# A change to a kernel

A Trainium2 kernel in raw Bass. Each change is traced through the code before it is run; then its result is given, and at the end why.

## The inputs

From the reference program:

~~~python
kernel_name = 'mk_sandwich_d1_jaxref_r8_e9c993'
~~~

The reference program's inputs, by name, type and shape:

~~~text
L0_attn_x: float32 [16, 512, 128]
L0_attn_wq_lat: float32 [128, 32]
L0_attn_wk_lat: float32 [128, 32]
L0_attn_wv_lat: float32 [128, 32]
L0_attn_wq_heads: float32 [32, 128]
L0_attn_wk_heads: float32 [32, 128]
L0_attn_wv_heads: float32 [32, 128]
L0_attn_w_proj: float32 [128, 128]
L0_attn_b_proj: float32 [128]
L0_ffn_Ws1: float32 [128, 512]
L0_ffn_bs1: float32 [512]
L0_ffn_Ws2: float32 [256, 128]
L0_ffn_bs2: float32 [128]
L0_ffn_We1: float32 [12, 128, 768]
L0_ffn_be1: float32 [12, 768]
L0_ffn_We2: float32 [12, 384, 128]
L0_ffn_be2: float32 [12, 128]
L0_ffn_Wr: float32 [128, 12]
L0_ffn_br: float32 [12]
~~~

## The kernel

This version passes the check below. Parts that the changes do not touch are left out, as marked.

~~~python
from contextlib import ExitStack
import concourse.bass as bass
from concourse import mybir
ALU = mybir.AluOpType
ACT = mybir.ActivationFunctionType
AX = mybir.AxisListType.X
F32 = mybir.dt.float32
BF16 = mybir.dt.bfloat16
I32 = mybir.dt.int32
P = 128
B, T, C = 16, 512, 128
NT = T // P
# ... lines 13 to 15 left out
E, HS, HR = 12, 256, 384
TAU = 1.5
EPS = 1e-5
MASKED = -1e30
RT = 2 * P
# ... lines 21 to 28 stand in the diff
QK_ROWS = HD * SLOTS
PARTS = tuple(16 * (Q_SLOTS.count(n) + K_SLOTS.count(n)) for n in range(3))
ROWS = P // 2
M_ROWS = slice(ROWS - 3, ROWS)
ROOM = B * T + RT
EXTRA = ROUTED - 2 * B * T // RT
BLANKS = (EXTRA + E) * RT // P
CHUNKS = HR // P
# ... lines 37 to 43 stand in the diff
    engine.wait_ge(sem, value)
    engine.sem_inc(passed, 1)
def ge(engine, sem, value):
    if not (isinstance(value, int) and value <= 0):
        engine.wait_ge(sem, value)
FIRST, LAST = -2, QUADS + 1
UNITS = 5
# ... lines 51 to 59 left out
EARLY = 2
LATE = 8
TWO_ONES = 1.0 + 16256.0 / 2 ** 23
BLANK_ROWS = 8
# ... lines 64 to 95 left out
def newton(pool, passed, sem, done, y, v, t):
    for _ in range(NEWTON):
# ... lines 98 to 104 left out
        done = done + 4
# ... lines 106 to 108 left out
def build(nc, a, out):
    with ExitStack() as ctx:
        def sb(name, shape, dt=F32):
            return ctx.enter_context(nc.sbuf_tensor(name, shape, dt))
        def sem(name):
            return ctx.enter_context(nc.semaphore(name))
# ... lines 115 to 117 left out
        ident = sb("ident", [P, P])
# ... lines 119 to 127 left out
        row_area = sb("row_area", [P, 2 * NT * ROW])
# ... lines 129 to 134 left out
        quad_area = sb("quad_area", [P, 6 * 1024])
# ... lines 136 to 140 left out
        blank = row_area[:, :].rearrange("p (r c) -> p r c", c=ROW)
        blank_tag = sb("blank_tag", [P, BLANKS])
# ... lines 143 to 148 left out
        iota_i = early[:, 12 * TILES:12 * TILES + ROUTED + E].bitcast(I32)
        tag_i = early[:, 12 * TILES + ROUTED + E:12 * TILES + ROUTED + E + BLANKS + 2 * TILES + E].bitcast(I32)
        pT = pT_area[:, :].rearrange("p (a n t) -> p a n t", a=2, n=5)
# ... lines 152 to 158 stand in the diff
        used = 6144
        def table(n):
            nonlocal used
            used += n
            assert used <= TILES * C
            return v_flat[:, used - n:used]
        def by_expert(t):
            return t.rearrange("p (t e) -> p t e", e=E)
        logit, lowest, masked, place = (by_expert(table(R * E)) for _ in range(4))
        onehot = table(2 * R * E).rearrange("p (k t e) -> p k t e", k=2, e=E)
        chosen = table(2 * R * E).rearrange("p (k t e) -> p k t e", k=2, e=E)
        both = table(R * E // 2).bitcast(BF16)
        counted = table(E // 2).bitcast(BF16)
        newly = table(E)
# ... lines 173 to 178 stand in the diff
        we1 = pT_area[:, 0:E * 2 * HR]
        maxima = sb("maxima", [P, 2, 2, 2, 16])
        m_neg = sb("m_neg", [P, 2, 16])
        m_rest = sb("m_rest", [P, 2, 16])
        m_part = sb("m_part", [P, 2, 2, 3, 8], BF16)
        mT_sb = sb("mT_sb", [48, 2, P], BF16)
# ... lines 185 to 194 stand in the diff
        xsT, ysT = (quad_area[:, at:at + 2 * RT].rearrange("p (a t) -> p a t", a=2) for at in (2048, 3072))
        ys = quad_area[:, 4096:4096 + 2 * RT].rearrange("p (a h c) -> p a h c", a=2, h=2)
        w1_cur = quad_area[:, 6 * 1024 - 4 * HR:].rearrange("p (a x) -> p a x", a=2)
# ... lines 198 to 209 left out
        before = sb("before", [P, P])
# ... lines 211 to 219 left out
        iota_f = sb("iota_f", [P, ROUTED + E])
        kept = split_area[:, E * HR:5 * 1024]
        etile = kept[0:1, 0:ROUTED].bitcast(I32)
        atile = kept[0:1, ROUTED:2 * ROUTED].bitcast(I32)
        rooms = sb("rooms", [P, E])
        pad_rows = kept[:, 2 * ROUTED + E:2 * ROUTED + 2 * E]
# ... lines 226 to 231 stand in the diff
        picked = area(0, 6).rearrange("p (a t k c) -> p a t k c", a=3, k=2, c=C)
        final = area(7, 2).rearrange("p (a t c) -> p a t c", a=2, c=C)
        root3 = area(9)[:, 0:9 * R].rearrange("p (a k t) -> p a k t", a=3, k=3)
        mv3 = area(9)[:, 9 * R:15 * R].rearrange("p (a t k) -> p a t k", a=3, k=2)
        rstd3 = area(9)[:, 15 * R:18 * R].rearrange("p (a t) -> p a t", a=3)
        shift = area(9)[:, 18 * R:21 * R].rearrange("p (a t) -> p a t", a=3)
# ... lines 238 to 246 stand in the diff
        s_x = [sem(f"x_loaded{n}") for n in range(len(X_LOADS))]; s_w = sem("w_loaded")
        s_const = sem("const_ready"); s_pstep = sem("pool_step")
# ... lines 249 to 262 left out
        s_passed = sem("waits_passed")
        s_zset = sem("zeros_set"); s_zero = sem("rows_zeroed")
        s_w2 = sem("small_weights_loaded"); s_be = sem("b_split"); s_bew = sem("b_stored")
        s_beT = sem("be_turned"); s_beTsb = sem("be_columns_ready"); s_bes = sem("be_columns_stored")
# ... lines 267 to 274 stand in the diff
        s_rt = sem("routing_step"); s_pref = sem("prefixes_done"); s_exw = sem("exp_of_difference")
        s_tagged = sem("rows_tagged"); s_idx = sem("slots_staged"); s_scat = [sem(f"rows_scattered{n}") for n in range(2)]
        s_cset = sem("counts_cleared"); s_table = sem("table_step"); s_tsum = sem("table_sums"); s_pad = sem("rows_padded")
        s_xs = [sem(f"xs_loaded{n}") for n in range(4)]
# ... lines 279 to 296 stand in the diff
        def quad_steps(engine, step):
            for g in range(FIRST, 4):
                step(g, g)
            with engine.Fori(1, B - EARLY) as it:
                for q in range(4):
                    step(4 + q, 4 * it + q)
# ... lines 303 to 333 left out
        def pad(engine, experts):
            engine.wait_ge(s_table, TABLE_STEPS)
            engine.wait_ge(s_zero, 16 * (BLANKS // BLANK_ROWS))
            for e in experts:
                row = engine.value_load(pad_row[0:1, e:e + 1], min_val=0, max_val=E * ROOM - RT)
                at = E * ROOM + (EXTRA + e) * RT
# ... lines 340 to 342 left out
        def _(sp):
# ... lines 344 to 389 left out
            def step(gs, g):
                if 0 <= gs - BLANK_FROM < BLANKS // BLANK_ROWS:
                    i = gs - BLANK_FROM
                    sp.wait_ge(s_zset, i + 1)
                    at = E * ROOM + BLANK_ROWS * i * P
                    sp.dma_start(xs_dram[at:at + BLANK_ROWS * P].rearrange("(r p) c -> p r c", p=P), blank).then_inc(s_zero, 16)
                if gs == 1:
                    sp.wait_ge(s_bew, 32)
                    sp.dma_start(bias_rows[:], b2_dram).then_inc(s_w2, 16)
                if 0 <= gs and gs + 3 < QUADS:
                    if gs > 0:
                        wait_apart(sp, s_st, UNITS * g, s_passed)
                    if gs == 1:
                        sp.wait_ge(s_first_st[1], sum(PARTS))
                    elif gs % 4 == 1:
                        for n in range(3):
                            wait_apart(sp, s_parts[n], PARTS[n] // 4 * (g - 1), s_passed)
                    load_quad((gs + 3) % 4, g + 3)
                if present("max_rows", gs):
                    slot = (gs + 1) % 4
                    sp.wait_ge(s_mT, g + 2)
                    for rg in range(2):
                        sp.dma_start(qk[ROWS * rg + M_ROWS.start:ROWS * rg + M_ROWS.stop, slot, 0].rearrange("p r (q t) -> p (r q) t", t=P),
                                     mT_sb[24 * rg:24 * rg + 24, (gs + 1) % 2, :]).then_inc(s_m[slot], 16)
                q = gs % 4
                if q and projects(gs):
                    heads_at = 4 * (g - q) + EARLY * HEADS
                    if q == 1:
                        wait_apart(sp, s_p1, g - q + 2, s_passed)
                        store_late(heads_at, 0, 0)
                    elif q == 2:
                        wait_apart(sp, s_split, 3 * (g - q) + 4, s_passed)
                        store_late(heads_at, 0, 1)
                        wait_apart(sp, s_p1, g - q + 4, s_passed)
                        store_late(heads_at, 1, 0)
                    else:
                        wait_apart(sp, s_split, 3 * (g - q) + 6, s_passed)
                        store_late(heads_at, 0, 2)
                elif q == 0 and projects(gs - 4):
                    wait_apart(sp, s_split, 3 * g, s_passed)
                    store_late(4 * g + (EARLY - 1) * HEADS, 1, 1)
                    store_late(4 * g + (EARLY - 1) * HEADS, 1, 2)
# ... lines 432 to 436 left out
                             a["L0_ffn_We2"][e].rearrange("(k p) d -> p k d", p=P)).then_inc(s_we, 16)
            for e in range(E):
# ... lines 439 to 459 stand in the diff
            def load_rows(ring, j, row):
                e = sp.value_load(etile[0:1, bass.ds(j, 1)], min_val=0, max_val=E - 1)
                sp.dma_start(xs[:, ring % 4], xs_dram[bass.ds(row, RT), :].rearrange("(h p) c -> p h c", p=P)).then_inc(s_xs[ring % 4], 16)
                sp.dma_start(be_cur[:, ring], beT_dram[bass.ds(e, 1)].rearrange("e p k -> p (e k)")).then_inc(s_xs[ring % 4], 16)
            firsts = [find_rows(j) for j in range(3)]
            sp.wait_ge(s_pad, 16 * E)
            for par in range(2):
                sp.wait_ge(s_scat[par], 8 * R * B)
# ... lines 468 to 470 left out
            def expert_tile(ns, n):
                if ns + 3 < ROUTED:
                    row = find_rows(n + 3)
# ... lines 474 to 479 stand in the diff
                sp.wait_ge(s_yst[par], 32 * ROUTED // 2)
            def pick(n):
                for h in range(2):
                    at = 2 * (R * n + NT * h) * P
                    sp.dma_start(picked[:, n % 3, NT * h:NT * h + NT].rearrange("p t k c -> p t (k c)"),
                                 ys_dram[at:at + 2 * NT * P].rearrange("(t p k) c -> p t (k c)", p=P, k=2)).then_inc(s_pick[n % 3], 16)
            for n in range(3):
                pick(n)
            for n in range(PAIRS + 2):
                if n + 3 < PAIRS:
                    sp.wait_ge(s_sum, n + 1)
# ... lines 491 to 497 left out
        def _(pool):
# ... lines 499 to 536 left out
            pool.tensor_copy(ident_bf[:], ident[:]).then_inc(s_const, 1)
            def blank_rows(i):
                if i == 0:
# ... lines 540 to 547 stand in the diff
            def split_maxima(gs, g):
                buf, done = gs % 2, 4 * (g + 2)
# ... lines 550 to 552 left out
                wait_apart(pool, s_neg, g + 3, s_passed)
                pool.tensor_copy(part_at[0], neg).then_inc(s_msplit, 1)
                wait_apart(pool, s_msplit, done + 1, s_passed)
                pool.tensor_tensor(left, neg, part_at[0], ALU.subtract).then_inc(s_msplit, 1)
                wait_apart(pool, s_msplit, done + 2, s_passed)
                pool.tensor_copy(part_at[1], left).then_inc(s_msplit, 1)
                wait_apart(pool, s_msplit, done + 3, s_passed)
                pool.tensor_tensor(part_at[2], left, part_at[1], ALU.subtract).then_inc(s_msplit, 1)
            def split_rows(gs, g, k):
# ... lines 562 to 567 left out
                done = 3 * first + 2 * i
                left = rest[:, 0, s, :]
                if what == 0:
                    pool.wait_ge(s_p1, first + 2 * s + 2)
                    ge(pool, s_split, done)
                    ins = pool.tensor_tensor(left, left, part[:, 0, s, 0, :], ALU.subtract)
                elif what == 1:
# ... lines 575 to 579 left out
                    ins = pool.tensor_copy(part[:, 0, s, 1, :], left)
                else:
# ... lines 582 to 584 left out
                    ins = pool.tensor_tensor(part[:, 0, s, 2, :], left, part[:, 0, s, 1, :], ALU.subtract)
                ins.then_inc(s_split, 2)
            def step(gs, g):
                if 0 <= gs - BLANK_FROM < BLANKS // BLANK_ROWS:
                    blank_rows(gs - BLANK_FROM)
                for n in range(UNITS):
                    if n == UNITS - 1 and present("max", gs):
                        split_maxima(gs, g)
                    if 0 <= gs < QUADS:
                        wait_apart(pool, s_exp, UNITS * g + n + 1, s_passed)
                        unit = pT[:, gs % 2, n]
                        if n in (0, 2):
                            masked = mask(unit.rearrange("p (k t) -> p k t", k=2)[:, :, 0:P], 2)
                        elif n in (1, 3):
                            mask(unit.rearrange("p (k t) -> p k t", k=2)[:, :, 0:P], 2)
                            masked = mask(unit.rearrange("p (k t) -> p k t", k=2)[:, :, 3 * P:], 2)
                        else:
                            masked = mask(unit.rearrange("p (i t) -> p i t", i=4)[:, :, 0:P], 4)
                        masked.then_inc(s_masked, 1)
                    if n in (1, 2) and projects(gs):
                        split_rows(gs, g, n - 1)
                if not 0 <= gs + 1 < QUADS:
                    return
                if gs < 0:
                    pool.wait_ge(s_vsb, 1)
                elif gs == NT - 1:
                    pool.wait_ge(s_vsb, B)
                ge(pool, s_pv, NT * (g - 2))
                q = (gs + 1) % 4
                if isinstance(g, int):
                    first = 4 * ((g + 1) // 4)
                    src = v_all[:, first:first + 4, 32 * q:32 * q + 32]
                else:
                    src = v_all[:, bass.ds(g + 1 - q, 4), 32 * q:32 * q + 32]
                pool.tensor_copy(v_cur[:, q, :, :, QUAD_AT[q % 2]:QUAD_AT[q % 2] + HD], src.rearrange("p t (h d) -> p t h d", d=HD)).then_inc(s_vcur, 1)
            quad_steps(pool, step)
# ... lines 621 to 641 stand in the diff
                    for h in range(2):
                        at = bass.IndirectOffsetOnAxis(ap=place_cur[:, (ns - 2) % 4, h:h + 1], axis=0)
                        pool.indirect_dma_start(ys_dram, at, ys[:, ns % 2, h, :], None).then_inc(s_yst[ns % 2], 16)
            expert_steps(pool, expert_tile)
            for n in range(PAIRS):
                ring = n % 3
# ... lines 648 to 650 left out
        def _(act):
# ... lines 652 to 654 left out
            act.activation(latT[:], ps[0:LAT, 0, 0:3 * P].rearrange("p (n c) -> p n c", n=3), ACT.Copy).then_inc(s_latT_sb, 1)
            act.wait_ge(s_wmul, 1)
            act.activation(w_qkv[:, 0, :], ps[:, 1, 0:C], ACT.Copy, scale=float(HD) ** -0.5)
            act.activation(w_qkv[:, 1:3, :], ps[:, 1, C:3 * C].rearrange("p (n c) -> p n c", n=2), ACT.Copy).then_inc(s_wsb, 1)
            def keep_xT(b):
                act.wait_ge(s_xT, b + 1)
                act.activation(y_flat[:, T * b:T * b + T], ps[:, xT_bank(b), :], ACT.Copy).then_inc(s_xT_sb, 1)
            def keep_v(b):
                act.wait_ge(s_vp, b + 1)
                act.activation(v_all[:, NT * b:NT * b + NT, :], ps[:, v_bank(b), :].rearrange("p (t c) -> p t c", c=C),
                               ACT.Copy).then_inc(s_vsb, 1)
# ... lines 666 to 673 left out
            def normal_rows(b):
                rows_of_batch_ready(act, b)
                for t in range(NT // 2 if b in SHARED_ROWS else 0, NT):
                    at = NT * b + t
# ... lines 678 to 708 left out
            def step(gs, g):
                for n in range(UNITS):
                    b = late_batch(gs, n)
                    if b is not None:
                        if b + 1 < B:
                            normal_rows(b + 1)
                        keep_xT(b)
                        keep_v(b - 1)
                    if gs == -1 and n == UNITS - 1:
                        keep_v(B - 1)
                    if 0 <= gs < QUADS:
                        act.wait_ge(s_st, UNITS * g + n + 1)
                        if gs == 0 and n == 0:
                            act.wait_ge(s_bew, 32)
                        if gs >= 2:
                            act.wait_ge(s_pv, NT * (g - 2) + LAST_READ[n] + 1)
                        bank = pair_at(gs, "exp", n)
                        act.activation(pT[:, gs % 2, n, :], ps[:, bank:bank + 2, :].rearrange("p a b -> p (a b)"),
                                       ACT.Exp).then_inc(s_exp, 1)
                    if n == 0 and present("turn_back", gs):
                        pair = (gs - 3) // 2 % 2
                        act.wait_ge(s_pv, NT * (g - 1))
                        ge(act, s_tb, g - 5)
                        act.activation(outT[:, pair, :], ps[:, PV_BANKS[pair], :], ACT.Copy).then_inc(s_outT, 2)
                    if n == 1 and present("max_rows", gs):
                        act.wait_ge(s_tm, g + 2)
                        if gs - 1 >= 0:
                            slot = (gs - 1) % 4
                            act.wait_ge(s_m[slot], 8 * (g - 1 - slot) + 32)
                        act.activation(mT_sb[:, (gs + 1) % 2, :], ps[0:48, rows_bank(gs), 0:64].bitcast(BF16),
                                       ACT.Copy).then_inc(s_mT, 1)
                if gs % 4 < 2 and projects(gs):
                    copy_rows(gs, g, gs % 4)
# ... lines 742 to 745 left out
            def stage_y(ns, n):
                ge(act, s_yT, n - 1)
                act.activation(ycur[:, ns % 2], tiles4(y_sb, n), ACT.Copy).then_inc(s_ycur, 1)
            def shared(ns, n):
                if ns % 2 == 0 and 0 <= ns - 6 < B:
                    act.wait_ge(s_rt, ROUTE_STEPS // 2 * (n - 6) + PICK_STEPS)
                    act.activation(top[:, 3, :], top[:, 2, :], ACT.Exp, scale=1.0 / TAU).then_inc(s_exw, 2)
# ... lines 753 to 764 stand in the diff
                    act.wait_ge(s_yT, n + 1)
                    ge(act, s_proj, n - 1)
                    act.activation(yT[:, par, :], ps[:, 0, :], ACT.Copy).then_inc(s_yTsb, 1)
                if 0 <= ns - 3 < B:
# ... lines 769 to 772 left out
                    act.activation(tiles4(kept_xT, n - 3), ps[:, 3, :].rearrange("p (t c) -> p t c", c=C), ACT.Copy).then_inc(s_xT2sb, 1)
                if 0 <= ns - 8 < B:
                    act.wait_ge(s_y2, n - 7)
                    act.activation(tiles4(ysum, n - 8), ps[:, 6, :].rearrange("p (t c) -> p t c", c=C), ACT.Copy).then_inc(s_ysum, 1)
                for j in range(2):
                    if j == 1 and ns + 1 < B:
                        stage_y(ns + 1, n + 1)
                    if 0 <= ns - 7 < B:
                        act.wait_ge(s_hg, 2 * n + j - 13)
                        ge(act, s_hid, 2 * n + j - 15)
                        act.activation(gel[:, j, :], ps[:, 4, :], ACT.Gelu, bias=b_s1[:, 2 + j:3 + j]).then_inc(s_gel, 1)
                if 0 <= ns - 2 < B:
# ... lines 785 to 799 stand in the diff
            pad(act, range(1, E, 2))
            act.wait_ge(s_we, 16 * 2 * E)
            def copy_w1(ns, n):
                e = act.value_load(etile[0:1, bass.ds(n, 1)], min_val=0, max_val=E - 1)
                act.activation(w1_cur[:, ns % 2, :], we1[:, bass.ds(e * (2 * HR), 2 * HR)], ACT.Copy).then_inc(s_w1c, 1)
            def copy_xsT(ns, n):
                act.wait_ge(s_xsT, n + 1)
                act.activation(xsT[:, ns % 2, :], ps[:, XS_BANKS[ns % 2], 0:RT], ACT.Copy).then_inc(s_xsTsb, 1)
            def expert_tile(ns, n):
                if ns < ROUTED:
                    for k in range(CHUNKS):
                        act.wait_ge(s_he, CHUNKS * n + k + 1)
                        ring = (CHUNKS * ns + k) % H_BANKS
                        act.activation(gelE[:, ring, :], ps[:, ring, 0:RT], ACT.Gelu,
                                       bias=be_cur[:, ns % 8, 3 + k:4 + k]).then_inc(s_ge, 1)
# ... lines 815 to 835 left out
        def _(pe):
# ... lines 837 to 984 left out
            def step(gs, g):
                if gs == 0:
                    pe.wait_ge(s_xT_sb, B)
                elif gs == 1:
                    pe.wait_ge(s_vsb, B)
                for at, (kind, n) in enumerate(items(gs)):
                    if present(kind, gs):
                        bank = pair_at(gs, kind, n)
                        wait_emptied(gs, g, at)
                        if kind == "max":
                            scores_by_query(gs, g, n, bank)
                        elif kind == "exp":
                            scores_by_key(gs, g, n, bank)
                        else:
                            project(gs, g, n, bank)
                    if kind == "max" and late_batch(gs, n) is not None:
                        turn_xn(late_batch(gs, n))
                        project_v(late_batch(gs, n) - 1)
                    if kind == "max" and gs == -1 and n == UNITS - 1:
                        project_v(B - 1)
                    if (kind, n) in PRODUCTS:
                        late, kb = PRODUCTS[kind, n]
                        if 0 <= gs - late < QUADS:
                            products(gs - late, g - late, kb)
                    if (kind, n) == ("exp", 1) and present("max_rows", gs):
                        turn_maxima(gs, g)
                    if (kind, n) == ("exp", 2) and present("turn_back", gs):
                        turn_back(gs, g)
# ... lines 1013 to 1016 left out
            pe.transpose(ps[:, 4, 0:7 * E], be_rows[:], ident[0:7 * E, 0:7 * E]).then_inc(s_beT, 1)
# ... lines 1018 to 1020 left out
            def shared(ns, n):
# ... lines 1022 to 1026 left out
                    last.then_inc(s_yT, 1)
                if 0 <= ns - 3 < B:
                    par = (ns - 3) % 2
# ... lines 1030 to 1036 stand in the diff
                    pe.wait_ge(s_hid, 2 * n - 14)
                    ge(pe, s_ysum, n - 8)
                    bias(6, 1)
# ... lines 1040 to 1044 left out
                if 0 <= ns - 3 < B:
                    par = (ns - 3) % 2
                    pe.wait_ge(s_xT2sb, n - 2)
                    ge(pe, s_lgsb, n - 3)
                    if ns % 2 == 0 and ns - 6 >= 0:
                        pe.wait_ge(s_rt, ROUTE_STEPS // 2 * (n - 6) + PICK_STEPS + 1)
                    for t in range(NT):
                        last = pe.matmul(ps[:, 7, t * E:(t + 1) * E], xT2[:, par, t * P:(t + 1) * P], w_r[:],
                                         start=True, stop=True)
                    last.then_inc(s_lg, 1)
                for j in range(2):
# ... lines 1056 to 1061 left out
                    if j == 0 and 0 <= ns < B:
# ... lines 1063 to 1066 left out
                        for t in range(NT):
                            last = pe.matmul(ps[:, 1 + par, t * C:(t + 1) * C], yT[:, par, t * P:(t + 1) * P], w_proj[:],
                                             start=False, stop=(t == NT - 1))
                        last.then_inc(s_proj, 1)
                if ns % 2 == 1 and 0 <= ns - 5 < B:
                    pe.wait_ge(s_lgsb, n - 2 if ns - 3 < B else B)
                    pe.wait_ge(s_rt, ROUTE_STEPS // 2 * (n - 5) + BOTH_STEP)
                    to = ps[:, 7, NT * E:NT * E + R * E]
                    pe.matmul(to, before_bf[:], both, start=True, stop=False)
                    for d in range(1, R):
                        pe.matmul(to[:, d * E:], all_bf[:], both[:, 0:(R - d) * E], start=False, stop=False)
                    earlier = counted.rearrange("p (o e) -> p o e", o=1).broadcast_to([P, R, E])
                    pe.matmul(to, all_bf[:], earlier, start=False, stop=True).then_inc(s_pref, 2)
                if ns == TABLE_AT:
                    tile_table()
            def tile_table():
                pe.wait_ge(s_rt, ROUTE_STEPS * B // 2)
# ... lines 1084 to 1087 left out
                pe.matmul(ps[0:E, 3, 0:1], ident[0:E, 0:E], small[0:E, 3:4], start=False, stop=True).then_inc(s_tsum, 1)
                pe.wait_ge(s_table, 9)
                pe.matmul(ps[0:1, 1, 0:ROUTED], ones[0:E, 0:1], ends[0:E], start=True, stop=True)
                pe.matmul(ps[0:1, 1, ROUTED:2 * ROUTED], small[0:E, 4:5], ends[0:E], start=True, stop=True).then_inc(s_tsum, 1)
            skewed(pe, shared)
            pe.wait_ge(s_ysum, B)
            def turn_rows(ns, j):
                pe.wait_ge(s_xs[ns % 4], 32 * (j // 4 + 1) if isinstance(j, int) else 8 * (j - ns % 4) + 32)
# ... lines 1096 to 1099 left out
            def expert_tile(ns, n):
                if ns < ROUTED:
# ... lines 1102 to 1104 left out
                    for k in range(CHUNKS):
                        ring = (CHUNKS * ns + k) % H_BANKS
# ... lines 1107 to 1141 left out
        def _(dve):
# ... lines 1143 to 1218 left out
            def take_maxima(gs, g, u):
                buf, bank = gs % 2, pair_at(gs, "max", u)
                grid = maxima[:, buf]
                to = (grid[:, :, 0, 0:16:5], grid[:, :, 1, 0:16:5], grid[:, :, 0, 11:15], grid[:, :, 1, 11:15], grid[:, :, :, 6:8])[u]
# ... lines 1223 to 1245 left out
            def step(gs, g):
                for u in range(UNITS):
                    if late_batch(gs, u) is not None:
                        normal_rows(late_batch(gs, u))
                    if u == 4 and present("turn_back", gs):
                        normalise(gs, g)
                    if present("max", gs):
                        take_maxima(gs, g, u)
                if present("max", gs):
                    join_maxima(gs, g)
            quad_steps(dve, step)
            numbers = iota_f[:, ROUTED:].rearrange("p (o e) -> p o e", o=1).broadcast_to([P, R, E])
            def wide(t):
                return t.rearrange("p (t o) -> p t o", o=1).broadcast_to([P, R, E])
            def pick_step(ns, n, i):
                done = ROUTE_STEPS // 2 * (n - 5) + i
                ge(dve, s_rt, done)
                k, source = (0, logit) if i < 5 else (1, masked)
                if i == 0:
                    dve.wait_ge(s_lgsb, n - 3)
                if i in (0, 6):
                    ins = dve.tensor_reduce(top[:, k, :], source, AX, ALU.max)
                elif i in (1, 7):
                    ins = dve.tensor_tensor(lowest, source, wide(top[:, k, :]), ALU.is_equal)
# ... lines 1270 to 1278 stand in the diff
                    ins = dve.tensor_tensor(by_expert(both), onehot[:, 0], onehot[:, 1], ALU.add)
                else:
                    ins = dve.tensor_tensor(top[:, 2, :], top[:, 1, :], top[:, 0, :], ALU.subtract)
                ins.then_inc(s_rt, 1)
            def place_step(ns, n, i):
                done = ROUTE_STEPS // 2 * (n - 6) + PICK_STEPS + i
                dve.wait_ge(s_rt, done)
                if i == 0:
                    dve.wait_ge(s_pref, n - 4)
                    base = rooms[:].rearrange("p (o e) -> p o e", o=1).broadcast_to([P, R, E])
                    ins = dve.tensor_tensor(place, by_expert(ps[:, 7, NT * E:NT * E + R * E]), base, ALU.add)
                elif i in (1, 2):
                    ins = dve.tensor_tensor(chosen[:, i - 1], onehot[:, i - 1], place, ALU.mult)
                elif i == 3:
                    if ns - 7 >= 0:
                        dve.wait_ge(s_idx, n - 6)
                    ins = dve.tensor_reduce(slot_f, chosen, AX, ALU.add)
                elif i == 4:
                    ins = dve.tensor_reduce(newly, both.rearrange("p (t e) -> p e t", e=E), AX, ALU.add)
                elif i == 5:
                    ins = dve.tensor_tensor(counted, counted, newly, ALU.add)
                elif i == 6:
                    dve.wait_ge(s_exw, n - 4)
                    ins = dve.tensor_scalar(top[:, 2, :], top[:, 3, :], 1.0, None, ALU.add)
                elif i == 7:
# ... lines 1304 to 1311 stand in the diff
                dve.wait_ge(s_root, ROOT_STEPS * (n - 1) + 1 + i)
                if i == 0:
                    ins = dve.tensor_scalar(v, mv2[:, par, cols, 1], EPS, None, ALU.add)
                elif i == 1:
                    ins = dve.tensor_scalar(half.bitcast(I32), v.bitcast(I32), 1, None, ALU.arith_shift_right)
                elif i == 2:
                    ge(dve, s_xn2, n - 3)
                    ins = dve.tensor_scalar(y.bitcast(I32), half.bitcast(I32), -1.0, float(0x5F3759DF), ALU.mult, ALU.add)
                elif i % 3 == 0:
                    ins = dve.tensor_tensor(t, y, y, ALU.mult)
                elif i % 3 == 1:
                    ins = dve.scalar_tensor_tensor(out=t, in0=t, scalar=-0.5, in1=v, op0=ALU.mult, op1=ALU.mult)
                else:
                    ins = dve.scalar_tensor_tensor(out=y, in0=t, scalar=1.5, in1=y, op0=ALU.add, op1=ALU.mult)
                ins.then_inc(s_root, 1)
            def hidden(ns, n, j):
# ... lines 1328 to 1331 left out
                dve.scalar_tensor_tensor(out=hid[:, par, j, :], in0=ps[:, 5, :], scalar=b_s1[:, j:j + 1],
                                         in1=gel[:, j, :], op0=ALU.add, op1=ALU.mult).then_inc(s_hid, 1)
            table_done = 0
            def tile_table():
                def then(ins):
# ... lines 1337 to 1359 left out
            def shared(ns, n):
# ... lines 1361 to 1369 left out
                if first or second:
# ... lines 1371 to 1374 left out
                    if second:
                        wait_apart(dve, s_z, n - 1, s_passed)
                        x4 = tiles4(x_sb, n - 2)
# ... lines 1378 to 1396 left out
                if third:
                    dve.wait_ge(s_lg, n - 2)
                    row = b_r[:].rearrange("p (o n) -> p o n", o=1).broadcast_to([P, NT, E])
                    half = (ns - 3) % 2
                    dve.tensor_tensor(logit[:, NT * half:NT * half + NT, :], by_expert(ps[:, 7, 0:NT * E]), row,
                                      ALU.add).then_inc(s_lgsb, 1)
                if 0 <= ns - 7 < B:
                    hidden(ns, n, 0)
                if first:
                    at = moved[:, 4 * n - 4:4 * n] if isinstance(n, int) else moved[:, bass.ds(4 * n - 4, 4)]
                    dve.scalar_tensor_tensor(out=at, in0=mv2[:, par, 0:NT, 0], scalar=-1.0, in1=rstd2[:, par, 0:NT],
                                             op0=ALU.mult, op1=ALU.mult)
                    x4 = tiles4(x_sb, n - 1)
# ... lines 1410 to 1416 left out
                    tile_table()
            dve.wait_ge(s_vcur, QUADS)
            dve.memset(counted, 0.0).then_inc(s_cset, 1)
            dve.wait_ge(s_cset, 1)
            skewed(dve, shared)
# ... lines 1422 to 1427 stand in the diff
                        if k == 0:
                            ge(dve, s_yeT, n - 1)
                        dve.scalar_tensor_tensor(out=hidT[:, par, k, :], in0=ps[:, ring, RT:2 * RT], scalar=be_cur[:, ns % 8, k:k + 1],
                                                 in1=gelE[:, ring, :], op0=ALU.add, op1=ALU.mult).then_inc(s_hide, 1)
                    ge(dve, s_yeT, n - 1)
                    e = dve.value_load(etile[0:1, bass.ds(n, 1)], min_val=0, max_val=E - 1)
                    dve.tensor_copy(w2_cur[:, par, :], we2[:, bass.ds(e * HR, HR)]).then_inc(s_w2c, 1)
# ... lines 1435 to 1441 stand in the diff
                                      weight_cur[:, (ns - 2) % 4].rearrange("p (h o) -> p h o", o=1).broadcast_to([P, 2, C]),
                                      ALU.mult).then_inc(s_yesb, 1)
            dve.wait_ge(s_we, 16 * 2 * E)
            for par in range(2):
                dve.wait_ge(s_scat[par], 8 * R * B)
            expert_steps(dve, expert_tile)
            for n in range(PAIRS + 2):
                if n < PAIRS:
                    par, ring = n % 2, n % 3
                    dve.wait_ge(s_sum, n + 1)
# ... lines 1452 to 1460 left out
                if n >= 2:
                    dve.wait_ge(s_normal, n - 1)
                    dve.tensor_tensor(final[:, n % 2], final[:, n % 2], pair_of(x_sb, n - 2), ALU.add).then_inc(s_fin, 1)
                if 1 <= n <= PAIRS:
                    ring = (n - 1) % 3
# ... lines 1466 to 1487 left out
~~~

## The check

Each version is built for the chip and then run in the instruction-level simulator with its race detector on. The run must end, and the outputs must be finite and agree with the reference within bounds. A version can fail by a data race, a semaphore race, a deadlock, NaN or inf, wrong values, a read of memory that it has not written, or a refusal by the build. The simulator fills memory that was never written with NaN and refuses most reads of bytes that still belong to an earlier tile.

## Change 1, to the kernel above

~~~diff
--- before.py
+++ after.py
@@ -21,8 +21,9 @@
 ROUTED = -(-(2 * B * T // RT + E - 1) // 4) * 4
 FAR = 16.0
 HUGE = 3e38
-ROW = C + 2
-VALUES, PLACE, WEIGHT = slice(0, C), slice(C, C + 1), slice(C + 1, C + 2)
+ROW = C + 4
+VALUES, PLACE, FIRST_W, SECOND_W, SECOND_E = slice(0, C), C, C + 1, C + 2, C + 3
+DEPTH = 8
 Q_SLOTS = (0, 0, 0, 1, 1, 2)
 K_SLOTS = (2, 0, 1, 0, 1, 0)
 SLOTS = len(Q_SLOTS)
@@ -37,7 +38,7 @@
 H_BANKS = 4
 XS_BANKS = (4, 5)
 YT_BANK, Y_BANK = 6, 7
-PICK_STEPS, BOTH_STEP, PLACE_STEPS = 13, 12, 9
+PICK_STEPS, BOTH_STEP, PLACE_STEPS = 13, 12, 10
 ROUTE_STEPS = PICK_STEPS + PLACE_STEPS
 TABLE_STEPS = 14
 def wait_apart(engine, sem, value, passed):
@@ -152,7 +153,6 @@
         v_flat = v_all[:].rearrange("p t c -> p (t c)")
         ycur = v_flat[:, 0:1024].rearrange("p (a t c) -> p a t c", a=2, c=C)
         yT = v_flat[:, 1024:2048].rearrange("p (a t) -> p a t", a=2)
-        xn2 = v_flat[:, 2048:3072].rearrange("p (a t c) -> p a t c", a=2, c=C)
         gel = v_flat[:, 3072:4096].rearrange("p (a t) -> p a t", a=2)
         hid = v_flat[:, 4096:6144].rearrange("p (a j t) -> p a j t", a=2, j=2)
         R = 2 * NT
@@ -173,6 +173,7 @@
         top = table(4 * R).rearrange("p (k t) -> p k t", k=4)
         slot_f = table(2 * R).rearrange("p (k t) -> p k t", k=2)
         pair_w = table(2 * R).rearrange("p (k t) -> p k t", k=2)
+        second_e, kept_e = table(R), table(R)
         small = table(8)
         ends = table(ROUTED)
         tile_row = ycur[0:1].rearrange("p a t c -> p (a t c)")[:, 0:2 * ROUTED].rearrange("p (k j) -> p k j", k=2)
@@ -185,10 +186,10 @@
         outT_area = sb("outT_area", [P, 2 * NT * ROW])
         outT = outT_area[:, 0:2 * T].rearrange("p (a t) -> p a t", a=2)
         be_rows = sb("be_rows", [E * 7, P])
-        beT = sb("beT", [P, E, 7])
-        be_cur = sb("be_cur", [P, 8, 7])
+        beT = sb("beT", [P, E, 8])
+        be_cur = sb("be_cur", [P, 8, 8])
         xT2 = xnT
-        rows_cur = [area_[:, :].rearrange("p (a t c) -> p a t c", a=2, c=ROW) for area_ in (row_area, outT_area)]
+        rows_cur = quad_area[:, 0:DEPTH * NT * ROW].rearrange("p (a t c) -> p a t c", a=DEPTH, c=ROW)
         xs = row_area[:, :].rearrange("p (a h c) -> p a h c", a=4, c=ROW)
         gelE = xnT[:].rearrange("p a t -> p (a t)").rearrange("p (a h) -> p a h", a=H_BANKS)
         hidT = quad_area[:, 0:2 * CHUNKS * RT].rearrange("p (a k t) -> p a k t", a=2, k=CHUNKS)
@@ -226,6 +227,7 @@
         pad_row = kept[0:1, 2 * ROUTED + 2 * E:2 * ROUTED + 3 * E].bitcast(I32)
         place_cur = sb("place_cur", [P, 4, 2], I32)
         weight_cur = sb("weight_cur", [P, 4, 2])
+        weight_other = sb("weight_other", [P, 4, 2])
         tag = sb("tag", [P, 2 * TILES])
         tags = tag[:, :].rearrange("p (k t) -> p k t", k=2)
         idx_cur = sb("idx_cur", [P, 2, 2, NT], I32)
@@ -238,9 +240,8 @@
         rden = sb("rden", [P, 2, NT, 4, 2])
         ps = ctx.enter_context(nc.psum_tensor("ps", [P, 8, 512], F32))
         qk_dram = nc.dram_tensor("qk_dram", [2, B * HEADS, QK_ROWS, T], BF16).ap()
-        beT_dram = nc.dram_tensor("beT_dram", [E, P, 7], F32).ap()
+        beT_dram = nc.dram_tensor("beT_dram", [E, P, 8], F32).ap()
         b2_dram = nc.dram_tensor("b2_dram", [3, 2, C], BF16).ap()
-        xn2_dram = nc.dram_tensor("xn2_dram", [B * T, C], F32).ap()
         xs_dram = nc.dram_tensor("xs_dram", [E * ROOM + BLANKS * P, ROW], F32).ap()
         ys_dram = nc.dram_tensor("ys_dram", [(2 * TILES + BLANKS) * P, C], F32).ap()
         X_LOADS = ((0, 2), (2, 4), (4, 8), (8, 16))
@@ -267,8 +268,7 @@
         s_we = sem("expert_weights_loaded")
         s_ycur = sem("ycur_ready"); s_yT = sem("yT_done"); s_yTsb = sem("yT_ready"); s_proj = sem("projected")
         s_st2 = sem("joint_stats"); s_root = sem("joint_root_steps"); s_z = sem("residual_ready")
-        s_shift2 = sem("shift2_ready"); s_xn2 = sem("xn2_ready"); s_store = [sem(f"xn2_stored{n}") for n in range(2)]
-        s_rowl = [sem(f"rows_loaded{n}") for n in range(2)]
+        s_shift2 = sem("shift2_ready"); s_xn2 = sem("xn2_ready")
         s_xT2 = sem("xT2_done"); s_xT2sb = sem("xT2_ready"); s_lg = sem("logits_done"); s_lgsb = sem("logits_ready")
         s_hg = sem("shared_g_done"); s_gel = sem("shared_gelu_ready"); s_ha = sem("shared_a_done"); s_hid = sem("shared_hidden_ready")
         s_y2 = sem("shared_y_done"); s_ysum = sem("shared_y_ready")
@@ -279,18 +279,13 @@
         s_xsT = sem("xsT_done"); s_xsTsb = sem("xsT_ready"); s_he = sem("expert_h_done"); s_ge = sem("expert_gelu_ready")
         s_hide = sem("expert_hidden_ready"); s_w1c = sem("w1_cur_ready"); s_w2c = sem("w2_cur_ready"); s_yeT = sem("expert_yT_done"); s_yeTsb = sem("expert_yT_ready")
         s_ye = sem("expert_y_done"); s_yesb = sem("expert_y_ready"); s_yst = [sem(f"ys_stored{n}") for n in range(2)]
-        s_tag = sem("tags_read"); s_sum = sem("routed_sums"); s_shift = sem("shift_ready"); s_normal = sem("normalised"); s_pick = [sem(f"rows_picked{n}") for n in range(3)]
+        s_tag = sem("places_read"); s_wt = sem("weight_steps"); s_sum = sem("routed_sums"); s_shift = sem("shift_ready"); s_normal = sem("normalised"); s_pick = [sem(f"rows_picked{n}") for n in range(3)]
         s_st3 = sem("stats3"); s_seedC = sem("seedC"); s_newtC = sem("newtonC"); s_fin = sem("final_steps")
         s_out = [sem(f"out_stored{n}") for n in range(2)]
         STEPS = B + 8
         TABLE_AT = B + 5
         def skewed(engine, step):
-            for n in range(10):
-                step(n, n)
-            with engine.Fori(5, B // 2 - 1) as it:
-                for k in range(2):
-                    step(10 + k, 2 * it + k)
-            for n in range(B - 2, STEPS):
+            for n in range(STEPS):
                 step(n, n)
         def routed_before(ns, n):
             return ROUTE_STEPS // 2 * (n - ns % 2) + ROUTE_STEPS
@@ -439,21 +434,6 @@
                 sp.dma_start(we1[:, e * 2 * HR:(e + 1) * 2 * HR], a["L0_ffn_We1"][e]).then_inc(s_we, 16)
             sp.wait_ge(s_beTsb, 1)
             sp.dma_start(beT_dram.rearrange("e p k -> p e k"), beT[:]).then_inc(s_bes, 16)
-            def tokens(b):
-                return xn2_dram[bass.ds(T * b, T)].rearrange("(t p) c -> p t c", p=P)
-            def move_rows(ns, n):
-                if 0 <= ns - 2 < B:
-                    par = (ns - 2) % 2
-                    sp.wait_ge(s_xn2, n - 1)
-                    sp.dma_start(tokens(n - 2), xn2[:, par]).then_inc(s_store[par], 16)
-                if 0 <= ns - 6 < B:
-                    par, b = (ns - 6) % 2, n - 6
-                    wait_apart(sp, s_store[par], 8 * (b - par) + 16, s_passed)
-                    if ns - 8 >= 0:
-                        wait_apart(sp, s_scat[par], 8 * R * (b - par), s_passed)
-                    for k in range(2):
-                        sp.dma_start(rows_cur[k][:, par, :, VALUES], tokens(b)).then_inc(s_rowl[par], 16)
-            skewed(sp, move_rows)
             pad(sp, range(0, E, 2))
             def find_rows(j):
                 return sp.value_load(atile[0:1, bass.ds(j, 1)], min_val=0, max_val=E * ROOM + (EXTRA - 1) * RT)
@@ -474,6 +454,7 @@
                     if ns > 0:
                         wait_apart(sp, s_xsT, n, s_passed)
                         wait_apart(sp, s_tag, 2 * n, s_passed)
+                        wait_apart(sp, s_wt, 3 * n, s_passed)
                     load_rows((ns + 3) % 8, n + 3, row)
             expert_steps(sp, expert_tile)
             for par in range(2):
@@ -540,8 +521,7 @@
                     chain(pool.memset(row_area[:], 0.0))
                 else:
                     pool.wait_ge(s_zero, 16 * i)
-                pool.tensor_copy(blank[:, :, PLACE],
-                                 blank_tag[:, BLANK_ROWS * i:BLANK_ROWS * (i + 1)].rearrange("p (r o) -> p r o", o=1)).then_inc(s_zset, 1)
+                pool.tensor_copy(blank[:, :, PLACE], blank_tag[:, BLANK_ROWS * i:BLANK_ROWS * (i + 1)]).then_inc(s_zset, 1)
             def mask(blocks, count):
                 return pool.affine_select(out=blocks, in_=blocks, compare_op=ALU.is_ge, fill=0.0, base=0,
                                           pattern=[[0, count], [1, P]], channel_multiplier=-1)
@@ -621,21 +601,22 @@
             def scatter(ns, n):
                 if 0 <= ns - 7 < B:
                     par, b = (ns - 7) % 2, n - 7
-                    pool.wait_ge(s_rowl[par], 16 * (b - par) + 32)
                     pool.wait_ge(s_tagged, n - 6)
                     wait_apart(pool, s_idx, n - 6, s_passed)
                     for t in range(NT):
                         for k in range(2):
                             at = bass.IndirectOffsetOnAxis(ap=idx_cur[:, par, k, t:t + 1], axis=0)
-                            pool.indirect_dma_start(xs_dram, at, rows_cur[k][:, par, t, :], None).then_inc(s_scat[par], 16)
+                            pool.indirect_dma_start(xs_dram, at, rows_cur[:, b % DEPTH, t, :], None).then_inc(s_scat[par], 16)
             skewed(pool, scatter)
             def expert_tile(ns, n):
                 if ns < ROUTED:
                     pool.wait_ge(s_xs[ns % 4], 32 * (n // 4 + 1) if isinstance(n, int) else 8 * (n - ns % 4) + 32)
                     if ns >= 4:
                         wait_apart(pool, s_yst[ns % 2], 16 * (n - ns % 2) - 32, s_passed)
-                    pool.tensor_copy(place_cur[:, ns % 4], xs[:, ns % 4, :, C]).then_inc(s_tag, 1)
-                    pool.tensor_copy(weight_cur[:, ns % 4], xs[:, ns % 4, :, C + 1]).then_inc(s_tag, 1)
+                    second = xs[:, ns % 4, :, SECOND_E]
+                    pool.tensor_tensor(second, second, be_cur[:, ns % 8, 7:8].broadcast_to([P, 2]), ALU.is_equal).then_inc(s_tag, 1)
+                    pool.wait_ge(s_tag, 2 * n + 1)
+                    pool.tensor_tensor(place_cur[:, ns % 4], xs[:, ns % 4, :, PLACE], second, ALU.add).then_inc(s_tag, 1)
                 if 0 <= ns - 2:
                     pool.wait_ge(s_tag, 2 * n - 2)
                     wait_apart(pool, s_yesb, n - 1, s_passed)
@@ -753,12 +734,10 @@
                 if 0 <= ns - 7 < B:
                     par, b = (ns - 7) % 2, n - 7
                     act.wait_ge(s_rt, routed_before(ns - 7, b))
-                    if ns - 9 >= 0:
-                        act.wait_ge(s_scat[par], 8 * R * (b - par))
-                    for k in range(2):
-                        tags4 = tags[:, k, 4 * b:4 * b + 4] if isinstance(b, int) else tags[:, k, bass.ds(4 * b, 4)]
-                        for at, t4 in ((PLACE, tags4), (WEIGHT, pair_w[:, k, 4 * par:4 * par + 4])):
-                            last = act.activation(rows_cur[k][:, par, :, at], t4.rearrange("p (t o) -> p t o", o=1), ACT.Copy)
+                    half = slice(NT * par, NT * par + NT)
+                    for at, t4 in ((PLACE, tags[:, 0, NT * b:NT * b + NT]), (FIRST_W, pair_w[:, 0, half]),
+                                   (SECOND_W, pair_w[:, 1, half]), (SECOND_E, kept_e[:, half])):
+                        last = act.activation(rows_cur[:, b % DEPTH, :, at], t4, ACT.Copy)
                     last.then_inc(s_tagged, 1)
                 if 0 <= ns < B:
                     par = ns % 2
@@ -785,15 +764,16 @@
                     par, b = (ns - 2) % 2, n - 2
                     act.wait_ge(s_shift2, n - 1)
                     ge(act, s_xT2, n - 3)
-                    if ns - 4 >= 0:
-                        act.wait_ge(s_store[par], 8 * (b - par))
+                    if b >= DEPTH:
+                        act.wait_ge(s_scat[par], 8 * R * (b - DEPTH - par) + 16 * R)
                     x4 = tiles4(x_sb, b)
                     for t in range(NT):
-                        last = act.activation(xn2[:, par, t, :], x4[:, t, :], ACT.Identity,
+                        last = act.activation(rows_cur[:, b % DEPTH, t, VALUES], x4[:, t, :], ACT.Identity,
                                               scale=rstd2[:, ns % 2, NT + t:NT + t + 1], bias=shift2[:, ns % 2, t:t + 1])
                     last.then_inc(s_xn2, 1)
             act.wait_ge(s_beT, 1)
             act.activation(beT[:, :, 0:6], ps[:, 4, 0:6 * E].rearrange("p (e k) -> p e k", e=E), ACT.Copy)
+            act.activation(beT[:, :, 7], iota_f[:, ROUTED:], ACT.Copy)
             act.activation(beT[:, :, 6], ps[:, 4, 6 * E:7 * E], ACT.Copy).then_inc(s_beTsb, 1)
             stage_y(0, 0)
             skewed(act, shared)
@@ -1030,7 +1010,7 @@
                     pe.wait_ge(s_xn2, n - 2)
                     ge(pe, s_xT2sb, n - 3)
                     for t in range(NT):
-                        last = pe.transpose(ps[:, 3, t * P:(t + 1) * P], xn2[:, par, t, :], ident[:])
+                        last = pe.transpose(ps[:, 3, t * P:(t + 1) * P], rows_cur[:, (ns - 3) % DEPTH, t, VALUES], ident[:])
                     last.then_inc(s_xT2, 1)
                 if 0 <= ns - 8 < B:
                     par = ns % 2
@@ -1270,9 +1250,9 @@
                 elif i in (2, 8):
                     ins = dve.tensor_tensor(lowest, lowest, numbers, ALU.mult)
                 elif i in (3, 9):
-                    ins = dve.tensor_reduce(top[:, 2, :], lowest, AX, ALU.min)
+                    ins = dve.tensor_reduce((top[:, 2, :], second_e)[k], lowest, AX, ALU.min)
                 elif i in (4, 10):
-                    ins = dve.tensor_tensor(onehot[:, k], numbers, wide(top[:, 2, :]), ALU.is_equal)
+                    ins = dve.tensor_tensor(onehot[:, k], numbers, wide((top[:, 2, :], second_e)[k]), ALU.is_equal)
                 elif i == 5:
                     ins = dve.scalar_tensor_tensor(out=masked, in0=onehot[:, 0], scalar=-HUGE, in1=logit, op0=ALU.mult, op1=ALU.add)
                 elif i == 11:
@@ -1304,8 +1284,10 @@
                     if ns - 7 >= 0:
                         dve.wait_ge(s_tagged, n - 6)
                     ins = dve.reciprocal(pair_w[:, 0, :], top[:, 2, :])
+                elif i == 8:
+                    ins = dve.tensor_tensor(pair_w[:, 1, :], top[:, 3, :], pair_w[:, 0, :], ALU.mult)
                 else:
-                    ins = dve.tensor_tensor(pair_w[:, 1, :], top[:, 3, :], pair_w[:, 0, :], ALU.mult)
+                    ins = dve.tensor_copy(kept_e, second_e)
                 ins.then_inc(s_rt, 1)
             def root_step(n, par, cols, i):
                 y, (v, half, t) = rstd2[:, par, cols], (root2[:, k, cols] for k in range(3))
@@ -1422,6 +1404,15 @@
             def expert_tile(ns, n):
                 if ns < ROUTED:
                     par = ns % 2
+                    if ns >= 4:
+                        ge(dve, s_yesb, n - 3)
+                    now, then = weight_cur[:, ns % 4], weight_other[:, ns % 4]
+                    dve.wait_ge(s_tag, 2 * n + 1)
+                    dve.tensor_tensor(now, xs[:, ns % 4, :, SECOND_E], xs[:, ns % 4, :, SECOND_W], ALU.mult).then_inc(s_wt, 1)
+                    dve.scalar_tensor_tensor(out=then, in0=xs[:, ns % 4, :, SECOND_E], scalar=0.0, in1=xs[:, ns % 4, :, FIRST_W],
+                                             op0=ALU.is_equal, op1=ALU.mult).then_inc(s_wt, 1)
+                    wait_apart(dve, s_wt, 3 * n + 2, s_passed)
+                    dve.tensor_tensor(now, now, then, ALU.add).then_inc(s_wt, 1)
                     for k in range(CHUNKS):
                         ring = (CHUNKS * ns + k) % H_BANKS
                         dve.wait_ge(s_ge, CHUNKS * n + k + 1)
@@ -1435,7 +1426,6 @@
                 if 0 <= ns - 2:
                     par = ns % 2
                     dve.wait_ge(s_ye, n - 1)
-                    dve.wait_ge(s_tag, 2 * n - 2)
                     if ns >= 4:
                         dve.wait_ge(s_yst[par], 16 * (n - par) - 32)
                     dve.tensor_tensor(ys[:, par], ps[:, Y_BANK, 0:RT].rearrange("p (h c) -> p h c", h=2),
~~~

### Trace

1. Hunks in order.
- ROW goes 130→132, with columns FIRST_W, SECOND_W, SECOND_E; DEPTH=8.
- PLACE_STEPS goes 9→10, so ROUTE_STEPS=PICK_STEPS+PLACE_STEPS changes.
- xn2 is dropped; `second_e, kept_e = table(R), table(R)` are added.
- beT/be_cur widen 7→8; rows_cur moves to `quad_area[:, 0:DEPTH * NT * ROW]`.
- weight_other is new; beT_dram is 8 wide; xn2_dram is gone.
- s_store and s_rowl go; s_wt comes.
- skewed is fully unrolled.
- SP move_rows is removed; the xs reload also waits s_wt.
- Pool: blank tag copy, scatter source, and flag plus place sum in expert_tile.
- ACT: tags into four columns, normalised rows straight into rows_cur, beT column 7.
- PE transposes from rows_cur.
- DVE: second_e in the pick steps, a place step 9 copying kept_e, weight steps on s_wt, one s_tag wait removed.

2. Sizes. rows_cur is 8*4*132=4224 of 6144 floats. row_area is 2*4*132=1056, and xs is 4*2*132=1056. Blank is 8 rows of 132. The v tables start at 6144. With R=8, E=12 they take 384+192+192+48+6+12+32+16+16+16+8+76=998, ending at 7142 below 8192. All fit.

3. Does the unrolled skewed cover the same steps? Before: 0..9, Fori 5..6 giving 10..13, then 14..23. Now: 0..23. Same steps, with integer n; `b % DEPTH` is therefore a Python number.

4. rows_cur reuse. ACT writes slot b%8 at b=8 after `act.wait_ge(s_scat[par], 8 * R * (b - DEPTH - par) + 16 * R)` = 0+128. Batch 0 issues 8 scatters of 16 = 128 on parity 0. For b=9 on parity 1, 64*0+128=128 again. For b=15, 64*6+128=512, which is four batches (1,3,5,7) at 128. The full counts match, so the slot is free. The PE transpose of the slot waits `s_xn2, n - 2`, after the write.

5. Does rows_cur collide with expert buffers in quad_area? hidT is 0:1536, xsT 2048:2560, ys from 4096 (overlapping up to 4224), w1_cur from 4608. DVE waits `dve.wait_ge(s_scat[par], 8 * R * B)` = 1024 = 8 batches*128 for both parities before expert_steps. ACT's xsT follows s_xsT, which follows SP's loads behind the same wait. w1_cur lies above 4224. Closed.

6. Does removing s_rowl leave the scatter source unready? The scatter waits `s_tagged, n - 6`. ACT's tag copies for b at step b+7 follow its row writes at step b+2 and, through DVE's logits (PE waited s_xn2), those writes are complete. All ACT tag copies are same-engine writes before the increment; ScalarE is a strict FIFO. Closed as far as printed.

7. The routing count. PICK_STEPS=13, PLACE_STEPS=10, so ROUTE_STEPS=23 instead of 22. The formulas use `ROUTE_STEPS // 2`, which is 11 in both cases. DVE adds one to s_rt per step: 13 pick steps at odd ns, 10 place steps at the next even ns (the new one, i==9, is `ins = dve.tensor_copy(kept_e, second_e)`). `tile_table` waits `ROUTE_STEPS * B // 2` = 184 = 8*23, so the designed total is 23 per pair.

8. First pair by hand: ns=5, n-5=0. Step i waits i; the count before it is i. Place at ns=6: `done` = 0+13+i, correct. Pair 0 ends at 23.

9. Second pair: ns=7, n-5=2, so `done = ROUTE_STEPS // 2 * (n - 5) + i` = 22+i. The true count once step i-1 has finished is 23+i. Step 0 (`tensor_reduce(top[:, k, :], source, AX, ALU.max)`) raises s_rt 23→24. Step 1 (`tensor_tensor(lowest, source, wide(top[:, k, :]), ALU.is_equal)`) waits only 23, which already holds when step 0 starts. It reads top[:,0] while step 0 may still be writing it. In the old code the value was 22+1=23 against a true 23, exact.

10. Can something else order step 1 after step 0? The Trainium skill says the DVE DRAIN does not make a same-engine read-after-write safe and that a [P,1] statistic was read stale without a semaphore. `i == 0` additionally waits only s_lgsb, and i==1 waits nothing further. Lines around the interleaving of pick_step with root_step are left out. The printed root_step waits `ROOT_STEPS * (n - 1) + 1 + i`, on root steps. These count root steps, and the one ahead of step 1 reaches back only to root step 0, issued before pick step 0; each later pick wait is short in the same way. The race stands.

11. Later pairs. For m=7 (ns=19), the waits are 154+i against 161+i, so seven steps are unordered. Across engines: PE's prefix matmul at ns=7 waits 22+BOTH_STEP=34. After pair 0's 23, step index 11 (both) completes at 35. So that `s_rt` wait alone does not show `both` written. ACT's exp at ns=8 waits 22+13=35, but the step that writes top[:,2] brings s_rt to 36, so this threshold is one short too. ACT's tagging uses `routed_before` = 11*2+23=45 against 46, so that `s_rt` wait alone does not cover the copy of kept_e. All are the same fault.

12. Does this hang anywhere? Every wrong threshold is lower than the true count, and 184 is reached. So no deadlock. It is not a semaphore race in itself either: s_rt has one incrementing engine, and the missing thing is an order between memory accesses.

13. Expert part. Pool computes the flag into SECOND_E, waits `s_tag, 2 * n + 1`, then adds it to PLACE. DVE waits 2n+1 before reading the flag. Tile 0: Pool steps raise s_tag to 1 then 2; consistent. DVE's final add waits 3n+2 and SP reloads only after s_wt 3n; consistent. be_cur column 7 comes from beT column 7, written by ACT from iota_f before `s_beTsb`; whether ACT has waited for iota_f rests on lines left out. The operands are SBUF only for Pool, legal.

14. The weight read for tile n-2 no longer has its own wait. At ns=n it is covered by `s_wt, 3 * n + 2` ≥ 3(n-2)+3. For the last tile, n=75, the add brings s_wt to 228, and at ns=77 no s_wt wait is printed; `s_ye` reaches back only through later DVE work. This is a possible second gap, much later and weaker.

15. Weighing. The parity loss of ROUTE_STEPS is met at the second routing pair (ns=7) on every schedule, between consecutive DVE steps. Values could also go stale, but the race detector meets the unordered pair first. The forecast is a data race on `top` and the other routing tables, from s_rt thresholds one too low.

Verdict before the run: it fails with a data race (chance of passing: 4 in 100).

### Result

The version was refused by the build.

~~~text
AssertionError: tensor_tensor on nc.gpsimd: is_equal with in0 dt.float32, in1 dt.float32 and out dt.float32 has no Pool-engine datapath: with a floating-point out the Pool engine runs only pow, or add, subtract and mult on floating-point inputs (neuron-cc: NCC_IBIR766 "the Pool engine only supports pow/add/subtract/mult for float TensorTensor", or NCC_IXCG966 / NCC_IXCG083 when in0 is a 32- or 64-bit integer); use nc.vector.tensor_tensor
  line 478, in build: @block.gpsimd
  line 626, in _: expert_steps(pool, expert_tile)
  line 302, in expert_steps: step(n, n)
  line 617, in expert_tile: pool.tensor_tensor(second, second, be_cur[:, ns % 8, 7:8].broadcast_to([P, 2]), ALU.is_equal).then_inc(s_tag, 1)
~~~

## Trying a fix

The message rejects a Pool `tensor_tensor` whose op is `is_equal` with float32 inputs and output. The change added that line in Pool's `expert_tile`, comparing SECOND_E with column 7 of `be_cur`. The comparison goes to VectorE, as the message advises. VectorE already consumes the flag, so it can also add it to PLACE; Pool then keeps the earlier plain copy to int32, counted by 2 so that the `s_tag` thresholds hold. With five `s_wt` increments per tile, Pool waits `5 * n + 2`, the last weight add `5 * n + 4`, and SP `5 * n`. Apart from the message, trace steps 7 to 11 hold: 23 routing steps break every printed `ROUTE_STEPS // 2`. Returning to 22 mends all of them; the `kept_e` copy goes uncounted before the last counted place step.

~~~diff
--- before.py
+++ after.py
@@ -39,5 +39,5 @@
 XS_BANKS = (4, 5)
 YT_BANK, Y_BANK = 6, 7
-PICK_STEPS, BOTH_STEP, PLACE_STEPS = 13, 12, 10
+PICK_STEPS, BOTH_STEP, PLACE_STEPS = 13, 12, 9
 ROUTE_STEPS = PICK_STEPS + PLACE_STEPS
 TABLE_STEPS = 14
@@ -455,5 +455,5 @@
                         wait_apart(sp, s_xsT, n, s_passed)
                         wait_apart(sp, s_tag, 2 * n, s_passed)
-                        wait_apart(sp, s_wt, 3 * n, s_passed)
+                        wait_apart(sp, s_wt, 5 * n, s_passed)
                     load_rows((ns + 3) % 8, n + 3, row)
             expert_steps(sp, expert_tile)
@@ -614,8 +614,6 @@
                     if ns >= 4:
                         wait_apart(pool, s_yst[ns % 2], 16 * (n - ns % 2) - 32, s_passed)
-                    second = xs[:, ns % 4, :, SECOND_E]
-                    pool.tensor_tensor(second, second, be_cur[:, ns % 8, 7:8].broadcast_to([P, 2]), ALU.is_equal).then_inc(s_tag, 1)
-                    pool.wait_ge(s_tag, 2 * n + 1)
-                    pool.tensor_tensor(place_cur[:, ns % 4], xs[:, ns % 4, :, PLACE], second, ALU.add).then_inc(s_tag, 1)
+                    wait_apart(pool, s_wt, 5 * n + 2, s_passed)
+                    pool.tensor_copy(place_cur[:, ns % 4], xs[:, ns % 4, :, PLACE]).then_inc(s_tag, 2)
                 if 0 <= ns - 2:
                     pool.wait_ge(s_tag, 2 * n - 2)
@@ -1285,8 +1283,7 @@
                         dve.wait_ge(s_tagged, n - 6)
                     ins = dve.reciprocal(pair_w[:, 0, :], top[:, 2, :])
-                elif i == 8:
+                else:
+                    dve.tensor_copy(kept_e, second_e)
                     ins = dve.tensor_tensor(pair_w[:, 1, :], top[:, 3, :], pair_w[:, 0, :], ALU.mult)
-                else:
-                    ins = dve.tensor_copy(kept_e, second_e)
                 ins.then_inc(s_rt, 1)
             def root_step(n, par, cols, i):
@@ -1408,9 +1405,13 @@
                         ge(dve, s_yesb, n - 3)
                     now, then = weight_cur[:, ns % 4], weight_other[:, ns % 4]
-                    dve.wait_ge(s_tag, 2 * n + 1)
+                    dve.wait_ge(s_xs[ns % 4], 32 * (n // 4 + 1) if isinstance(n, int) else 8 * (n - ns % 4) + 32)
+                    second, place_f = xs[:, ns % 4, :, SECOND_E], xs[:, ns % 4, :, PLACE]
+                    dve.tensor_tensor(second, second, be_cur[:, ns % 8, 7:8].broadcast_to([P, 2]), ALU.is_equal).then_inc(s_wt, 1)
+                    wait_apart(dve, s_wt, 5 * n + 1, s_passed)
+                    dve.tensor_tensor(place_f, place_f, second, ALU.add).then_inc(s_wt, 1)
                     dve.tensor_tensor(now, xs[:, ns % 4, :, SECOND_E], xs[:, ns % 4, :, SECOND_W], ALU.mult).then_inc(s_wt, 1)
                     dve.scalar_tensor_tensor(out=then, in0=xs[:, ns % 4, :, SECOND_E], scalar=0.0, in1=xs[:, ns % 4, :, FIRST_W],
                                              op0=ALU.is_equal, op1=ALU.mult).then_inc(s_wt, 1)
-                    wait_apart(dve, s_wt, 3 * n + 2, s_passed)
+                    wait_apart(dve, s_wt, 5 * n + 4, s_passed)
                     dve.tensor_tensor(now, now, then, ALU.add).then_inc(s_wt, 1)
                     for k in range(CHUNKS):
~~~

The refused Pool operation is gone, and Pool's remaining float-to-int32 copy is the form that built before. The thresholds follow the five increments in VectorE's order, and SP reloads only after both `s_wt` and `s_tag`. The routing total returns to 22, so left-out waits should agree too. Risks are the new early use of `quad_area`, the ordering of `iota_f` for ScalarE, and left-out lines that still expect the removed layout. Passing looks somewhat more likely than not. Chance of passing: 64 in 100.

The patched version passed the check.

The run confirms that the build accepts the patched version and that the check passes; it was not run on a chip. The patch cures the fault for the check, moving the flag and place sum from Pool to VectorE. Neither hunk group was tested alone, so the return to 22 is not proven needed. With 23 steps the first pair's thresholds would still be exact; those of every later pair fall short. Pool's `s_xs` wait is now redundant.

## Why change 1 failed

The deciding rule is the message's own: with a floating-point output, Pool's `tensor_tensor` is limited to pow, or to add, subtract and mult on floating-point inputs. No ordering or count is involved. Before the change, Pool's `expert_tile` issued two `tensor_copy` instructions and two indirect DMAs, and compared nothing; the routing compares were already on `dve`.

On a chip. The build refuses this version, so no program exists and nothing reaches a chip.

The trace in hindsight. The forecast was wrong. Step 13 met the failing instruction and closed it with "The operands are SBUF only for Pool, legal". It checked memory space but not the operation against engine and dtype. The printed code gives all three: `ALU.is_equal`, Pool, and F32 by default from `sb`. The printed Pool `tensor_tensor` lines of the passing kernel use `ALU.subtract` alone, while the `tensor_tensor` compares stand on `dve`, a cue to question the new one.

The arithmetic of steps 8 to 11 stands: `ROUTE_STEPS` is 23, twice `23 // 2` is 22, and the thresholds fall one short at the second pair and seven short at the last. The race itself was never run, because the build stopped first; the patched version removes the shortfall in the same patch.

Step 14 called the last weight read a possible gap. The patched version adds no wait there and passes. The later `s_hide` increments follow the weight steps in VectorE's queue, so the `s_ye` wait likely orders the read through TensorE, whose lines there are left out.

To carry over. When a change adds a Pool `tensor_tensor`, check its ALU operation against the dtypes of inputs and output, not only that the operands are in SBUF: the message allows a float output only pow, or add, subtract and mult on float inputs. Do this before tracing races, since a refused build comes first.
